# Per-layer depth of the weighted-row ring and its lookahead in the collect phase, with the scan buffers of the last layer laid over that ring

A Trainium2 kernel in raw Bass, reviewed for correctness before it was run.

## The reference

~~~python
import numpy as np
import jax
import jax.numpy as jnp
def _softmax(x, axis=-1):
    return jax.nn.softmax(x, axis=axis)
def _gelu(x):
    return jax.nn.gelu(x, approximate=True)
def _silu(x):
    return jax.nn.silu(x)
def _sigmoid(x):
    return jax.nn.sigmoid(x)
def _layernorm(x, axis=-1, eps=1e-05):
    m = jnp.mean(x, axis=axis, keepdims=True)
    v = jnp.var(x, axis=axis, keepdims=True)
    return (x - m) / jnp.sqrt(v + eps)
def _scatter_add(tgt, idx, src, axis=0):
    return tgt.at[idx].add(src)
def _segment_sum(src, seg, n):
    return jax.ops.segment_sum(src, seg, n)
kernel_name = 'mk_gnn_resnorm_d1_gnn_r8_e66906'
def setup_inputs(seed: int=0):
    np.random.seed(seed)
    _w = jnp.asarray
    def _rec_inputs():
        import jax
        import jax.numpy as jnp
        _gk = jax.random.key(seed)
        x = -6.415e-05 + 1 * jax.random.normal(jax.random.fold_in(_gk, 1), (2500, 512), jnp.float32)
        src = jax.random.randint(jax.random.fold_in(_gk, 2), (40000,), 0, 2500, jnp.int32)
        dst = jax.random.randint(jax.random.fold_in(_gk, 3), (40000,), 0, 2500, jnp.int32)
        _o = jnp.argsort(dst, stable=True)
        src = src[_o]
        dst = dst[_o]
        edge_type_10 = jax.random.randint(jax.random.fold_in(_gk, 12), (40000,), 0, 10, jnp.int32)
        edge_weight = 0.000747931 + 0.998196 * jax.random.normal(jax.random.fold_in(_gk, 13), (40000,), jnp.float32)
        return (x, src, dst, edge_type_10, edge_weight)
    x, src, dst, edge_type_10, edge_weight = _rec_inputs()
    def _L0_gnn_setup():
        import jax, jax.numpy as jnp
        import numpy as np
        N, E, H, D, C, L = (2500, 40000, 8, 64, 512, 2)
        def layer_norm(x, g, b, eps=1e-05):
            mu = x.mean(-1, keepdims=True)
            var = ((x - mu) ** 2).mean(-1, keepdims=True)
            return (x - mu) / jnp.sqrt(var + eps) * g + b
        key = jax.random.key(seed)
        ks = jax.random.split(key, 14)
        s = 0.02
        x = jax.random.normal(ks[0], (N, C), jnp.float32)
        edge_index = jax.random.randint(ks[1], (2, E), 0, N, jnp.int32)
        edge_type = jax.random.randint(ks[2], (E,), 0, 10, jnp.int32)
        edge_repre = jax.random.normal(ks[3], (E,), jnp.float32)
        Wq = jax.random.normal(ks[4], (L, C, C), jnp.float32) * s
        Wk = jax.random.normal(ks[5], (L, C, C), jnp.float32) * s
        Wv = jax.random.normal(ks[6], (L, C, C), jnp.float32) * s
        Ws = jax.random.normal(ks[7], (L, C, C), jnp.float32) * s
        bq = jnp.zeros((L, C), jnp.float32)
        bk = jnp.zeros((L, C), jnp.float32)
        bv = jnp.zeros((L, C), jnp.float32)
        bs = jnp.zeros((L, C), jnp.float32)
        W1 = jax.random.normal(ks[8], (C, 2 * C), jnp.float32) * s
        b1 = jnp.zeros((2 * C,), jnp.float32)
        W2 = jax.random.normal(ks[9], (2 * C, C), jnp.float32) * s
        b2 = jnp.zeros((C,), jnp.float32)
        ln_g = jnp.ones((C,), jnp.float32)
        ln_b = jnp.zeros((C,), jnp.float32)
        return {'x': x, 'edge_index': edge_index, 'edge_type': edge_type, 'edge_repre': edge_repre, 'Wq': Wq, 'bq': bq, 'Wk': Wk, 'bk': bk, 'Wv': Wv, 'bv': bv, 'Ws': Ws, 'bs': bs, 'W1': W1, 'b1': b1, 'W2': W2, 'b2': b2, 'ln_g': ln_g, 'ln_b': ln_b}
    _L0_gnn_all = _L0_gnn_setup()
    _L0_gnn_in = {k: v for k, v in _L0_gnn_all.items() if k in ('Wq', 'bq', 'Wk', 'bk', 'Wv', 'bv', 'Ws', 'bs', 'W1', 'b1', 'W2', 'b2', 'ln_g', 'ln_b')}
    del _L0_gnn_all
    return {'x': x, 'src': src, 'dst': dst, 'edge_type_10': edge_type_10, 'edge_weight': edge_weight, 'L0_gnn_Wq': _L0_gnn_in['Wq'], 'L0_gnn_bq': _L0_gnn_in['bq'], 'L0_gnn_Wk': _L0_gnn_in['Wk'], 'L0_gnn_bk': _L0_gnn_in['bk'], 'L0_gnn_Wv': _L0_gnn_in['Wv'], 'L0_gnn_bv': _L0_gnn_in['bv'], 'L0_gnn_Ws': _L0_gnn_in['Ws'], 'L0_gnn_bs': _L0_gnn_in['bs'], 'L0_gnn_W1': _L0_gnn_in['W1'], 'L0_gnn_b1': _L0_gnn_in['b1'], 'L0_gnn_W2': _L0_gnn_in['W2'], 'L0_gnn_b2': _L0_gnn_in['b2'], 'L0_gnn_ln_g': _L0_gnn_in['ln_g'], 'L0_gnn_ln_b': _L0_gnn_in['ln_b']}
def reference(x, src, dst, edge_type_10, edge_weight, L0_gnn_Wq, L0_gnn_bq, L0_gnn_Wk, L0_gnn_bk, L0_gnn_Wv, L0_gnn_bv, L0_gnn_Ws, L0_gnn_bs, L0_gnn_W1, L0_gnn_b1, L0_gnn_W2, L0_gnn_b2, L0_gnn_ln_g, L0_gnn_ln_b):
    import jax
    import jax.numpy as jnp
    def _L0_gnn_ref(x, edge_index, edge_type, edge_repre, Wq, bq, Wk, bk, Wv, bv, Ws, bs, W1, b1, W2, b2, ln_g, ln_b):
        import jax, jax.numpy as jnp
        import numpy as np
        N, E, H, D, C, L = (2500, 40000, 8, 64, 512, 2)
        def layer_norm(x, g, b, eps=1e-05):
            mu = x.mean(-1, keepdims=True)
            var = ((x - mu) ** 2).mean(-1, keepdims=True)
            return (x - mu) / jnp.sqrt(var + eps) * g + b
        src, dst = (edge_index[0], edge_index[1])
        enc = x
        scale = 1.0 / jnp.sqrt(jnp.float32(D))
        for l in range(L):
            q = (x @ Wq[l] + bq[l]).reshape(N, H, D)
            k = (x @ Wk[l] + bk[l]).reshape(N, H, D)
            v = (x @ Wv[l] + bv[l]).reshape(N, H, D)
            a = (q[dst] * k[src]).sum(-1) * scale
            amax = jax.ops.segment_max(a, dst, num_segments=N)
            amax = jnp.where(jnp.isfinite(amax), amax, 0.0)
            e = jnp.exp(a - amax[dst])
            denom = jax.ops.segment_sum(e, dst, num_segments=N)
            alpha = e / (denom[dst] + 1e-16)
            agg = jax.ops.segment_sum(alpha[:, :, None] * v[src], dst, num_segments=N).reshape(N, C)
            x = agg + (x @ Ws[l] + bs[l]) + enc
        x = layer_norm(x, ln_g, ln_b)
        x = jax.nn.relu(x @ W1 + b1) @ W2 + b2 + x
        x = layer_norm(x, ln_g, ln_b)
        return x + enc
    edge_index = jnp.stack([src, dst])
    x = _layernorm(x + _L0_gnn_ref(x, edge_index, edge_type_10, edge_weight, L0_gnn_Wq, L0_gnn_bq, L0_gnn_Wk, L0_gnn_bk, L0_gnn_Wv, L0_gnn_bv, L0_gnn_Ws, L0_gnn_bs, L0_gnn_W1, L0_gnn_b1, L0_gnn_W2, L0_gnn_b2, L0_gnn_ln_g, L0_gnn_ln_b), axis=-1)
    return x
_drawn_inputs = setup_inputs
def setup_inputs(seed=0):
    import zlib
    import numpy as np
    out = dict(_drawn_inputs(seed))
    spreads = {'L0_gnn_bq': (0.0, 0.8),
     'L0_gnn_bk': (0.0, 0.8),
     'L0_gnn_bv': (0.0, 0.1),
     'L0_gnn_bs': (0.0, 0.1),
     'L0_gnn_b1': (0.0, 0.542),
     'L0_gnn_b2': (0.0, 0.1),
     'L0_gnn_ln_g': (1.0, 0.2),
     'L0_gnn_ln_b': (0.0, 0.1)}
    factors = {'L0_gnn_Wq': 5.039, 'L0_gnn_Wk': 4.929}
    for name, (base, spread) in spreads.items():
        noise = np.random.default_rng([zlib.crc32(name.encode()), seed]).standard_normal(out[name].shape)
        drawn = base * np.exp(spread * noise) if base else spread * noise
        out[name] = jnp.asarray(drawn.astype(out[name].dtype))
    for name, factor in factors.items():
        out[name] = (out[name] * factor).astype(out[name].dtype)
    return out
~~~

## The kernel before

This version passed the check below.

Parts that the change does not touch are left out, as marked.

~~~python
import concourse.bass as bass
from concourse import mybir
from contextlib import ExitStack
F32 = mybir.dt.float32
F32R = mybir.dt.float32r
U8 = mybir.dt.uint8
BF16 = mybir.dt.bfloat16
I32 = mybir.dt.int32
ALU = mybir.AluOpType
ACT = mybir.ActivationFunctionType
AX = mybir.AxisListType
P = 128
NODES, EDGES, C, HEADS, LAYERS = 2500, 40000, 512, 8, 2
HID = 2 * C
D = C // HEADS
KC = C // P
FC = HID // P
BLOCKS = -(-NODES // P)
ROWS = BLOCKS * P
TPS = 2
SE = TPS * P
EDGE_ROWS = -(-EDGES // SE)
STEPS = EDGE_ROWS + BLOCKS - 1
TILES = STEPS * TPS
STEP_GROUPS = 2
TABLE = STEP_GROUPS * P
FINE_ROWS = -(-EDGES // P)
FINE = FINE_ROWS + BLOCKS - 1
FINE_GROUPS = -(-FINE // P)
FINE_TABLE = FINE_GROUPS * P
SCORE_STEPS = -(-FINE // TPS)
CHUNKS = P // HEADS
CT = -(-FINE // CHUNKS)
SCORED = CT * CHUNKS
SLOTS = CT * P
HALF = 8
TAIL = SCORE_STEPS % HALF
BODY = 2 * HALF
LISTED = STEPS + HALF
RING, V_RING = HALF, BODY
PRODS = 2
EVS = 4
HOT_STEPS, HOTS = 2, 4
PAIR = HOT_STEPS * SE
AGG = C + HEADS
XS = 4
LOCALS = 4
BIASES = 4
KEY_BIAS = slice(96, 98)
NONE = 255
OUTS = 3
SIDE = 3 * KC + 1
PER_STEP = -(-OUTS * SIDE // HALF)
BIG = 1e30
PAD_DST = 1 << 20
EPS = 1e-5
assert STEPS % BODY == 0 and STEPS <= TABLE and SCORED <= FINE_TABLE and SCORED == -(-SCORE_STEPS // HALF) * HALF * TPS
Q_BY = 5
assert all(-(-i * FINE_ROWS // BLOCKS) // TPS >= HALF * (i - 1) + Q_BY for i in range(1, BLOCKS))
class Shared:
    pass
class Phase:
    def __init__(self, nc, stack, tag):
        self.nc, self.stack, self.tag, self.sems = nc, stack, tag, []
    def sb(self, name, shape, dt=F32):
        return self.stack.enter_context(self.nc.sbuf_tensor(f"{self.tag}_{name}", shape, dt))
    def ps(self, name, shape):
        return self.stack.enter_context(self.nc.psum_tensor(f"{self.tag}_{name}", shape, F32))
    def sem(self, name):
        self.sems.append(self.nc.alloc_semaphore(f"{self.tag}_{name}"))
        return self.sems[-1]
    def give_back(self):
        self.nc.clear_and_free_semaphores(self.sems)
        self.nc.all_engine_barrier()
def chain(eng, sem):
    count = [0]
    def link(ins):
        count[0] += 1
        ins.then_inc(sem, 1)
        eng.wait_ge(sem, count[0])
    return link
def eight_values(nc, engine, row, n, largest):
    return nc.values_load_multi_w_load_instructions(
        row[0:1, bass.ds(n, HALF)], engines=[engine], min_val=0, max_val=largest,
# ... lines 85 to 113 left out
def first_keys(nc, k):
    with ExitStack() as stack:
        ph = Phase(nc, stack, "keys0")
        KS = 4
# ... lines 118 to 123 left out
        raw = ph.sb("raw", [P, 2, KC, C])
        flat_xt = lambda b, part: xt[:, b % XS, part].rearrange("p c n -> p (c n)")
        matrices = (k.Wk, k.Wq, k.Wv, k.Ws)
        split_at = (w_k, k.wq, k.w_v, k.w_skip)
        bias_rows = (k.bq, k.bv, k.bs)
        half = lambda i: slice(i * KC // 2, (i + 1) * KC // 2)
        cols = EDGE_ROWS * SE // P
        dst_i, dst_f = ph.sb("dst_i", [P, cols], I32), ph.sb("dst_f", [P, cols])
# ... lines 132 to 139 left out
        GROUPS_OF = (STEP_GROUPS, FINE_GROUPS)
        number = [ph.sb(f"number{u}", [P, n]) for u, n in enumerate(GROUPS_OF)]
        begun, active = ([ph.sb(f"{name}{u}", [P, n, BLOCKS]) for u, n in enumerate(GROUPS_OF)] for name in ("begun", "active"))
        WHAT = (4, 3)
# ... lines 144 to 150 left out
        local8 = ph.sb("local8", [P, FINE_GROUPS, P], U8)
        spare = 3 * SLOTS + 2
        def fine(n):
            return k.work[:, spare + n * FINE_TABLE:spare + (n + 1) * FINE_TABLE].rearrange("p (g e) -> p g e", e=P)
        assert spare + 6 * FINE_TABLE <= BLOCKS * AGG
        fine_src_i, fine_dst_i = fine(0).bitcast(I32), fine(1).bitcast(I32)
        fine_src, fine_dst, fine_local, key = fine(2), fine(3), fine(4), fine(5)
# ... lines 158 to 167 left out
        QUART = 512 // P
        QUARTS = -(-CT // QUART)
# ... lines 170 to 191 left out
        TABLES_AT, KEYS_AT, ENDS_AT, STEPS_AT = 11, 13, 16, 17
# ... lines 193 to 201 left out
        with nc.Block() as block:
            @block.sync
            def _(sp):
# ... lines 205 to 212 left out
                for b in range(BLOCKS):
# ... lines 214 to 234 left out
                    if b == BLOCKS - 2:
                        sp.wait_ge(fresh_known, 1)
                        sp.dma_start(k.fresh_d, fresh).then_inc(fresh_out, 16)
                sp.wait_ge(others_known, 1)
                sp.dma_start(k.others_d[0], of_first).then_inc(others_out, 16)
# ... lines 240 to 408 left out
            def _(dve):
# ... lines 410 to 434 left out
                SHIFTS = (SE.bit_length() - 1, P.bit_length() - 1)
# ... lines 436 to 552 left out
                def spread_keys():
                    v.tensor_copy(key8, by_chunk.unsqueeze(3).to_broadcast([P, CT, CHUNKS, HEADS])).then_inc(keys_ready, 1)
                def mark_starts():
                    dve.wait_ge(keys_copied, QUARTS)
# ... lines 557 to 559 left out
                def scale_starts():
                    v.tensor_scalar(fresh[:, 1:SLOTS], fresh[:, 1:SLOTS], -BIG, None, ALU.mult).then_inc(fresh_known, 1)
                    v.tensor_copy(ends[:, 0:1], key_s[:, 0:1])
                    link(v.tensor_copy(ends[:, 1:2], key_s[:, SLOTS - 1:SLOTS]))
# ... lines 564 to 667 left out
def score(nc, k, layer):
    with ExitStack() as stack:
# ... lines 670 to 678 left out
        if later:
            with ExitStack() as early:
                early.enter_context(nc.sbuf_tensor("score_pad", [P, BLOCKS * 2 * C - 2 * KC * C], F32))
                w_raw = early.enter_context(nc.sbuf_tensor("score_w_raw", [P, 2, KC, C], F32))
# ... lines 683 to 705 left out
        FULL = (BLOCKS - 1) // 2
        PAIRS = HALF // HOT_STEPS
        assert FULL * 2 + 1 == BLOCKS - 1 and SCORE_STEPS == BLOCKS * HALF + TAIL and TAIL % HOT_STEPS == 0 and 2 < TAIL < HALF
        with nc.Block() as block:
            @block.gpsimd
            def _(pool):
                gather_rows(nc, k, pool, k.k_d, rows, k.src_t[:], index, 1, first_index,
                            lambda half, turn, times: pool.wait_ge(index_ready, half + 1), asked, k.k_in, [multiplied], SCORE_STEPS)
            @block.sync
            def _(sp):
# ... lines 716 to 725 left out
                def store_skip(half, place):
                    node = first_node(place)
                    sp.wait_ge(skip_done, half + 1)
                    sp.dma_start(k.skip_d[layer][bass.ds(node, P), :], skip[:]).then_inc(skip_stored, 16)
                def locals_of(half, slots):
                    for i in slots:
# ... lines 732 to 751 left out
                def load_matrix(i):
                    sp.dma_start(w_raw[:, i], matrices[i][layer].rearrange("(c p) n -> p c n", p=P)).then_inc(w_raw_in[i], 16)
                load_xt(first_node(0), 0)
                load_local(0, 0)
# ... lines 756 to 784 left out
            def _(pe):
# ... lines 786 to 803 left out
                def body(it, sides):
                    for h in range(len(sides)):
# ... lines 806 to 808 left out
                        for s in range(HALF if len(sides) == 2 else TAIL):
# ... lines 810 to 812 left out
                            if s % HOT_STEPS == 0:
                                pe.wait_ge(hot_ready, PAIRS * half + s // HOT_STEPS + 1)
                            if s == Q_BY and sides[h] == "all":
                                pe.wait_ge(q_split, half + 2)
# ... lines 817 to 840 left out
            def _(dve):
# ... lines 842 to 872 left out
                def body(it, sides, weights=False):
                    for h in range(len(sides)):
                        half = 2 * it + h
                        n = BODY * it + HALF * h
                        ends = len(sides) == 1
                        steps = TAIL if ends else HALF
                        step = None
                        for s in range(steps):
                            before, step = step, dve.snap(n + (s + RING + 1))
                            multiply(step, s, half + 1)
                            if s == 0 and not ends:
                                nc.vector.tensor_copy(index[:, 1 - h, :], sources[:, bass.ds((half + 1) * HALF * TPS, HALF * TPS)]
                                                      ).then_inc(index_ready, 1)
# ... lines 886 to 903 left out
            def _(act):
# ... lines 905 to 917 left out
                                         ).then_inc(hot_ready, 1)
                def weight_high(i):
                    act.wait_ge(w_raw_in[i], 16)
                    nc.scalar.activation(split_at[i][0][:], w_raw[:, i], ACT.Copy).then_inc(w_hi, 1)
                one_hot(0, 0, 0, 1)
                q_hi(0)
                one_hot(1, 1, 1, 1)
                if later:
                    weight_high(0)
                def body(it, sides, weights=False):
                    ends = len(sides) == 1
                    for s in range(TAIL if ends else BODY):
                        half = 2 * it + s // HALF
                        n = BODY * it + s
                        if s % HOT_STEPS == HOT_STEPS - 1 and not (ends and s >= TAIL - 2 * HOT_STEPS + 1):
                            ahead = s % HALF // HOT_STEPS + 2
                            act.wait_ge(multiplied, n + RING + 1)
                            one_hot(PAIRS * half + ahead, ahead % LOCALS, ahead % 2, half + ahead // LOCALS + 1)
                        if weights and s == 0:
                            weight_high(1)
                        if s % HALF == 2 and sides[s // HALF][0]:
                            q_hi(half + 1)
                        if s % HALF == 6 and sides[s // HALF][1]:
                            take_v(half)
                if later:
                    body(0, ((True, True), (True, True)), True)
                with act.Fori(1 if later else 0, FULL) as it:
                    body(it, ((True, True), (True, True)))
                body(FULL, ((True, True), (False, True)))
                body(FULL + 1, ((False, False),))
        ph.give_back()
def soften_collect(nc, k, layer):
    more = layer + 1 < LAYERS
    with ExitStack() as stack:
        ph = Phase(nc, stack, f"coll{layer}")
        seeds = [ph.sb(f"seeds{i}", [1, HEADS, CHUNKS]) for i in range(2)]
        carry = [ph.sb(f"carry{i}", [1, HEADS, CHUNKS]) for i in range(2)]
        carry_ch = [ph.sb(f"carry_ch{i}", [1, CHUNKS, HEADS]) for i in range(2)]
        carry_col = ph.sb("carry_col", [P, 2])
        rows = ph.sb("rows", [P, V_RING, TPS, C])
        TURNS = 2 * V_RING // HALF
        index = ph.sb("index", [P, TURNS, HALF * TPS], I32)
        with ExitStack() as early:
            others = [early.enter_context(nc.sbuf_tensor(f"coll{layer}_others{i}", [P, SLOTS], F32)) for i in range(2)]
        hot = ph.sb("hot", [P, HOTS, HOT_STEPS * TPS, P])
        ev = ph.sb("ev", [P, EVS, TPS, AGG])
        e_now = ph.sb("e_now", [P, 2, HALF * TPS, HEADS])
        assert HOTS * HOT_STEPS * TPS * P + EVS * TPS * AGG + 2 * HALF * TPS * HEADS >= 2 * SLOTS
        src_up = ph.sb("src_up", [P, TILES], I32)
        local_up = ph.sb("local_up", [P, LISTED * TPS])
        block_up, order_up = ph.sb("block_up", [1, STEPS], I32), ph.sb("order_up", [1, BLOCKS], I32)
        score_up = ph.sb("score_up", [1, STEPS], I32)
        inv = ph.sb("inv", [P, HEADS])
        with ExitStack() as early:
            fresh, fwd, bwd = (early.enter_context(nc.sbuf_tensor(f"coll{layer}_{n}", [P, w], F32))
                               for n, w in (("fresh", SLOTS + 1), ("fwd", SLOTS), ("bwd", SLOTS)))
        if more:
            w_k = [ph.sb(f"w_k_{part}", [P, KC, C], F32R) for part in ("hi", "lo")]
            with ExitStack() as once:
                raw = once.enter_context(nc.sbuf_tensor("coll_raw", [P, 2, KC // 2, C], F32))
                rows_raw = once.enter_context(nc.sbuf_tensor("coll_rows_raw", [BIASES, C], F32))
                rows_hi, rows_lo = (once.enter_context(nc.sbuf_tensor(f"coll_rows_{part}", [BIASES, C], F32R)) for part in ("hi", "lo"))
            xt = ph.sb("xt", [P, 2, 2, KC, P], F32R)
            x, skip = ph.sb("x", [P, C]), ph.sb("skip", [P, C])
            k_out = ph.sb("k_out", [P, 2, C])
            flat_xt = lambda u, part: xt[:, u, part].rearrange("p c n -> p (c n)")
            half_rows = lambda i: slice(i * KC // 2, (i + 1) * KC // 2)
            matrices, split_at = (k.Wk, k.Wq), (w_k, k.wq)
            bias_rows = (k.bq, k.bv, k.bs, k.bk)
        banks = ph.ps("banks", [P, 8, 512])
        flat_banks = banks[:].rearrange("p b n -> p (b n)")
        big, small, cols = flat_banks[:, 0:6 * 512], banks[:, 6, 0:2 * P], banks[:, 6, 2 * P:2 * P + 2]
        n_sums = 2 if more else 3
        sums = [banks[:, 2 * i:2 * i + 2, 0:AGG // 2] for i in range(n_sums)]
        sum_slots = [s % n_sums for s in range(BODY)]
        if BODY % n_sums:
            sum_slots[BODY - 1] = 1
        def steps_since(s):
            return next(d for d in range(1, BODY + 1) if sum_slots[(s - d) % BODY] == sum_slots[s])
        out_ps, xt_ps = [banks[:, 4, :], banks[:, 5, :]], banks[:, 6, :]
        e_ps = banks[:, 7, 0:2 * HALF * TPS * HEADS].rearrange("p (u t h) -> p u t h", u=2, h=HEADS)
        iota_ps = banks[:, 7, 512 - P:512]
        sorted_out, turned = ph.sem("sorted_out"), ph.sem("turned")
        ends_ready, ends_turned = ph.sem("ends_ready"), ph.sem("ends_turned")
        carry_ready, carry_turned = ph.sem("carry_ready"), ph.sem("carry_turned")
        first_met, max_known, others_in = ph.sem("first_met"), ph.sem("max_known"), ph.sem("others_in")
        less_max, raised, back, steps = ph.sem("less_max"), ph.sem("raised"), ph.sem("back"), ph.sem("steps")
        e_known, cleared, fresh_in = ph.sem("e_known"), ph.sem("cleared"), ph.sem("fresh_in")
        gathered_before = layer * STEPS // V_RING
        sources_turned, first_index = ph.sem("sources_turned"), ph.sem("first_index")
        index_in = [ph.sem(f"index_in{i}") for i in range(TURNS)]
        asked = ph.sem("asked")
        tables_up = ph.sem("tables_up")
        hot_ready, ev_dve, ev_act = ph.sem("hot_ready"), ph.sem("ev_dve"), ph.sem("ev_act")
        summed, added = ph.sem("summed"), ph.sem("added")
        e_taken, e_placed = ph.sem("e_taken"), ph.sem("e_placed")
        if more:
            raw_in = [ph.sem("raw_in0"), ph.sem("raw_in1")]
            w_hi, w_lo = ph.sem("w_hi"), ph.sem("w_lo")
# ... lines 1017 to 1020 left out
        LOOPS = STEPS // BODY
        HALVES = STEPS // HALF
        READY = 3
        assert all(-(-STEPS * (j + 1) // (BLOCKS * HALF)) <= j + READY for j in range(BLOCKS - 1)) and HALVES == BLOCKS - 1 + READY
        FIRST = READY // 2 + 1
        scores = k.edge[:, 1:SCORED + 1, :].rearrange("p (c g) h -> p g c h", g=CT)
        flat = lambda x: x[:].rearrange("p h c -> p (h c)")
        flip = lambda x: x[:, ::-1]
        QUART = 4
        QUARTS = -(-CT // QUART)
        back_bank = lambda n: big[:, n % 4 * 512:(n % 4 + 1) * 512]
        def wait_from(eng, sem, count):
            if not isinstance(count, int) or count > 0:
                eng.wait_ge(sem, count)
        def node_block(eng, j):
            return eng.value_load(order_up[0:1, bass.ds(j, 1)], min_val=0, max_val=BLOCKS - 1)
        with nc.Block() as block:
            @block.gpsimd
            def _(pool):
                nc.gpsimd.tensor_copy(src_up[:].rearrange("p (s t) -> p s t", t=TPS), k.step_src[:, ::-1, :]).then_inc(sources_turned, 1)
                pool.wait_ge(sources_turned, 1)
                gather_rows(nc, k, pool, k.v_d, rows, src_up[:], index, TURNS - 1, first_index,
                            lambda half, turn, times: pool.wait_ge(index_in[turn], 16 * (times + 1)), asked, k.v_in, [ev_dve], STEPS)
            @block.sync
            def _(sp):
                n = HALF * TPS
                sp.dma_start(fresh[:], k.fresh_d).then_inc(fresh_in, 16)
                for i in range(2):
                    sp.dma_start(others[i][:], k.others_d[i]).then_inc(others_in, 16)
                def load(half, turn):
                    sp.dma_start(index[:, turn, :], src_up[:, bass.ds(half * n, n)]).then_inc(index_in[turn], 16)
                def load_when_free(half, turn):
                    sp.wait_ge(ev_dve, V_RING + HALF * (half - TURNS + 1))
                    load(half, turn)
                def load_raw(m, i):
                    w = matrices[m][layer + 1].rearrange("(c p) n -> p c n", p=P)
                    sp.dma_start(raw[:, i], w[:, half_rows(i)]).then_inc(raw_in[i], 16)
                def first_node(j):
                    return sp.snap(node_block(sp, j) * P)
                def load_skip(j):
                    node = first_node(j)
                    wait_from(sp, x_ready, j)
                    sp.dma_start(skip[:], k.skip_d[layer][bass.ds(node, P), :]).then_inc(skip_in, 16)
                def store_xt(j, u):
                    node = first_node(j)
# ... lines 1066 to 1072 left out
                def blocks_in(half, turn):
                    if not isinstance(half, int) or half < HALVES - READY:
                        load_when_free(half + READY, (turn + READY) % TURNS)
                    store_xt(half - 4, turn % 2)
                    if not isinstance(half, int) or half > 4:
                        store_k(half - 5, (turn + 1) % 2)
                    load_skip(half - 2)
# ... lines 1080 to 1082 left out
                load(TURNS - 1, TURNS - 1)
                if not more:
                    with sp.Fori(1, HALVES // TURNS) as it:
                        for turn in range(TURNS):
# ... lines 1087 to 1089 left out
                else:
# ... lines 1091 to 1093 left out
                    for i, b in enumerate(bias_rows):
                        sp.dma_start(rows_raw[i:i + 1, :], b[layer + 1:layer + 2, :]).then_inc(rows_in, 16)
                    for i in range(2):
                        sp.wait_ge(w_lo, i + 1)
# ... lines 1098 to 1124 left out
            def _(pe):
# ... lines 1126 to 1130 left out
                nc.tensor.matmul(small[0:1, 0:P], fwd[:, SLOTS - 1:SLOTS], k.ident[:], start=True, stop=True)
                nc.tensor.matmul(small[0:1, P:2 * P], bwd[:, 0:1], k.ident[:], start=True, stop=True).then_inc(ends_turned, 1)
                pe.wait_ge(carry_ready, 1)
                for i in range(2):
# ... lines 1135 to 1159 left out
                def body(it, turns, products):
                    for s in range(BODY):
                        n = BODY * it + s
                        h = s // HALF
                        if s % HOT_STEPS == 0:
                            pe.wait_ge(hot_ready, BODY // HOT_STEPS * it + s // HOT_STEPS + 1)
                        step = pe.snap(n + (V_RING + 1))
                        pe.wait_ge(ev_dve, step)
# ... lines 1168 to 1170 left out
                        else:
                            pe.wait_ge(added, n + (V_RING + 1 + n_sums - steps_since(s)))
                        for t in range(TPS):
                            m = hot[:, s // HOT_STEPS % HOTS, (s % HOT_STEPS) * TPS + t, :]
# ... lines 1175 to 1196 left out
            def _(dve):
                dve.sem_inc(ev_dve, V_RING)
                link = chain(dve, steps)
                v = nc.vector
                scan = lambda out, flags, data, first: v.tensor_tensor_scan(out, flags, data, first, ALU.add, ALU.max)
                before, after = fresh[:, 0:SLOTS], fresh[:, 1:SLOTS + 1]
                v.tensor_copy(fwd[:].rearrange("p (g c h) -> p g c h", g=CT, h=HEADS), scores).then_inc(sorted_out, 1)
                for t in seeds:
                    v.memset(t[:], -BIG)
# ... lines 1206 to 1212 left out
                dve.wait_ge(fresh_in, 16)
                link(scan(fwd[:], before, big[:, 0:SLOTS], -BIG))
                scan(flip(bwd), flip(after), flip(fwd), -BIG).then_inc(ends_ready, 1)
                dve.wait_ge(ends_turned, 1)
                a, b = slice(1, CHUNKS), slice(0, CHUNKS - 1)
                last_f = small[0:1, 0:P].rearrange("p (c h) -> p h c", h=HEADS)
                first_b = small[0:1, P:2 * P].rearrange("p (c h) -> p h c", h=HEADS)
                link(v.tensor_tensor(seeds[0][:, :, a], last_f[:, :, b], k.seed_f[:, :, a], ALU.add))
                link(v.tensor_tensor(seeds[1][:, :, b], first_b[:, :, a], k.seed_b[:, :, b], ALU.add))
# ... lines 1222 to 1229 left out
                for n in range(QUARTS + 2):
                    if n < QUARTS:
                        at = quarters[n]
                        v.scalar_tensor_tensor(bwd[:, at], others[0][:, at], carry_col[:, 0:1], bwd[:, at], ALU.add, ALU.max
                                               ).then_inc(first_met, 1)
                    if 0 < n <= QUARTS:
                        at = quarters[n - 1]
                        dve.wait_ge(first_met, n)
                        v.scalar_tensor_tensor(bwd[:, at], others[1][:, at], carry_col[:, 1:2], bwd[:, at], ALU.add, ALU.max
                                               ).then_inc(max_known, 1)
                    if n > 1:
                        at = quarters[n - 2]
                        dve.wait_ge(max_known, n - 1)
                        v.tensor_tensor(fwd[:, at], big[:, at], bwd[:, at], ALU.subtract).then_inc(less_max, 1)
                def one_hot(pair, slot):
                    n = HOT_STEPS * TPS
                    nc.vector.tensor_tensor(hot[:, slot], iota_ps.unsqueeze(1).to_broadcast([P, n, P]),
                                            local_up[:, bass.ds(pair * n, n)].unsqueeze(2).to_broadcast([P, n, P]),
                                            ALU.is_equal).then_inc(hot_ready, 1)
                def place_e(half, u):
                    dve.wait_ge(e_taken, half + 1)
                    nc.vector.tensor_copy(e_ps[:, u], e_now[:, u]).then_inc(e_placed, 1)
                def weigh(n, s, times, half):
                    if s % HALF == 0:
                        dve.wait_ge(e_placed, half + 1)
                    dve.wait_ge(k.v_in[s % V_RING], 16 * TPS * (gathered_before + times))
                    nc.vector.tensor_tensor(
                        ev[:, s % EVS, :, 0:C].rearrange("p t (h d) -> p t h d", d=D),
                        rows[:, s % V_RING].rearrange("p t (h d) -> p t h d", d=D),
                        e_ps[:, s // HALF, s % HALF * TPS:(s % HALF + 1) * TPS, :].unsqueeze(3).to_broadcast([P, TPS, HEADS, D]),
                        ALU.mult).then_inc(ev_dve, 1)
                def block_sums(node_block):
                    return k.work[:, bass.ds(node_block * AGG, AGG)]
                def add(n, s, own):
                    at = block_sums(own).rearrange("p (b n) -> p b n", b=2)
                    dve.wait_ge(summed, n + EVS + 1)
                    dve.wait_ge(added, n + (V_RING + n_sums))
                    nc.vector.tensor_tensor(at, at, sums[sum_slots[s]], ALU.add).then_inc(added, 1)
                def weight_low(m, i):
                    dve.wait_ge(w_hi, 2 * m + i + 1)
                    hi, lo = (part[:, half_rows(i)] for part in split_at[m])
                    v.tensor_tensor(lo, raw[:, i], hi.bitcast(F32), ALU.subtract).then_inc(w_lo, 1)
                def rows_low():
                    dve.wait_ge(rows_high, 1)
                    v.tensor_tensor(rows_lo[:], rows_raw[:], rows_hi[:].bitcast(F32), ALU.subtract).then_inc(rows_split, 1)
                def assemble(j, own, part):
                    sums_at, total = (block_sums(own)[:, at] for at in (slice(0, C), slice(C, AGG)))
                    if part == 0:
                        v.tensor_scalar(inv[:], total, 1e-16, None, ALU.add).then_inc(x_steps, 1)
                        dve.wait_ge(x_steps, 3 * j + 1)
                        v.reciprocal(inv[:], inv[:]).then_inc(x_steps, 1)
                    elif part == 1:
                        dve.wait_ge(x_steps, 3 * j + 2)
                        wait_from(dve, x_turned, j)
                        v.tensor_tensor(x[:].rearrange("p (h d) -> p h d", h=HEADS), sums_at.rearrange("p (h d) -> p h d", h=HEADS),
                                        inv[:].unsqueeze(2).to_broadcast([P, HEADS, D]), ALU.mult).then_inc(x_steps, 1)
                    else:
                        dve.wait_ge(x_steps, 3 * j + 3)
                        dve.wait_ge(skip_in, 16 * (j + 1))
                        v.tensor_tensor(x[:], x[:], skip[:], ALU.add).then_inc(x_ready, 1)
                def low_part(j, u):
                    dve.wait_ge(hi_ready, j + 1)
                    v.tensor_tensor(flat_xt(u, 1), xt_ps, flat_xt(u, 0).bitcast(F32), ALU.subtract).then_inc(lo_ready, 1)
                dve.sem_inc(summed, EVS)
                dve.sem_inc(added, V_RING + n_sums)
                if more:
                    dve.sem_inc(lo_ready, 1)
                dve.wait_ge(tables_up, 1)
                dve.wait_ge(less_max, QUARTS)
                one_hot(0, 0)
                one_hot(1, 1)
                dve.wait_ge(cleared, 1)
                place_e(0, 0)
                weigh(0, 0, 1, 0)
                weigh(1, 1, 1, 0)
                for pair in range(2, HOTS - 1):
                    one_hot(pair, pair)
                def body(it, last, blocks, weights):
                    for s in range(BODY):
                        n = BODY * it + s
                        h, at = s // HALF, s % HALF
                        if not (last and s >= BODY - 2):
                            weigh(n + 2, (s + 2) % BODY, it + (s + 2) // V_RING + 1, 2 * it + (s + 2) // HALF)
                        if blocks[h] and last and s == BODY - 1:
                            low_part(2 * it + h - READY, 1 - h)
                        if at == 0:
                            owners = eight_values(nc, mybir.EngineType.DVE, block_up, n, BLOCKS - 1)
                        add(n, s, owners[at])
                        pair = s // HOT_STEPS
                        if s % HOT_STEPS == HOT_STEPS - 1 and not (last and pair + HOTS - 1 >= BODY // HOT_STEPS):
                            one_hot(BODY // HOT_STEPS * it + pair + HOTS - 1, (pair + HOTS - 1) % HOTS)
                        if at == 5 and not (last and h == 1):
                            place_e(2 * it + h + 1, 1 - h)
                        if weights and at in (2, 4):
                            weight_low(h, at // 2 - 1)
                        if weights and s == 6:
                            rows_low()
                        if blocks[h]:
                            j = 2 * it + h - READY
                            if at == 1:
                                dve.wait_ge(added, HALF * (2 * it + h) + (V_RING + n_sums))
                                own = node_block(dve, j)
                                assemble(j, own, 0)
                            if at in (2, 3):
                                assemble(j, own, at - 1)
                            if at == 7 and not (last and h == 1):
                                low_part(j, 1 - h)
                if not more:
                    with dve.Fori(0, LOOPS - 1) as it:
                        body(it, False, (False, False), False)
                    body(LOOPS - 1, True, (False, False), False)
                else:
                    body(0, False, (False, False), True)
                    body(1, False, (False, True), False)
                    with dve.Fori(2, LOOPS - 1) as it:
                        body(it, False, (True, True), False)
                    body(LOOPS - 1, True, (True, True), False)
                    j = BLOCKS - 1
                    dve.wait_ge(added, STEPS + V_RING + n_sums)
                    own = node_block(dve, j)
                    for part in range(3):
                        assemble(j, own, part)
                    low_part(j, 1)
            @block.scalar
            def _(act):
                act.sem_inc(ev_act, V_RING)
                nc.scalar.activation(k.work[:], k.ones[:, 0:1].to_broadcast([P, BLOCKS * AGG]), ACT.Copy, scale=0.0
                                     ).then_inc(cleared, 1)
                for n in range(QUARTS + 1):
                    if n < QUARTS:
                        at = slice(n * QUART * P, min((n + 1) * QUART, CT) * P)
                        act.wait_ge(less_max, n + 1)
                        nc.scalar.activation(bwd[:, at], fwd[:, at], ACT.Exp, scale=float(D) ** -0.5).then_inc(raised, 1)
                    if n > 0:
                        g = (n - 1) * QUART
                        m = min(QUART, CT - g)
                        act.wait_ge(back, n)
                        nc.scalar.activation(scores[:, g:g + m],
                                             back_bank(n - 1)[:, 0:m * P].rearrange("p (g c h) -> p g c h", g=m, h=HEADS),
                                             ACT.Copy).then_inc(e_known, 1)
                def entries(half):
# ... lines 1371 to 1390 left out
                def body(it, last, highs, takes, weights):
                    for s in range(BODY):
                        n = BODY * it + s
                        h, at = s // HALF, s % HALF
                        half = 2 * it + h
                        if at == 0:
                            act.wait_ge(e_taken, half + 1)
                        act.wait_ge(summed, n + 1)
                        nc.scalar.activation(ev[:, s % EVS, :, C:AGG], e_now[:, h, at * TPS:(at + 1) * TPS, :], ACT.Copy
                                             ).then_inc(ev_act, 1)
                        if at == 1 and not (last and h == 1):
                            wait_from(act, e_placed, half)
                            next_entries = entries(half + 1)
                        if 1 <= at <= 4 and not (last and h == 1):
                            for i in (2 * at - 2, 2 * at - 1):
                                take_e(1 - h, i, next_entries[i])
# ... lines 1407 to 1419 left out
                none = (False, False)
                if not more:
                    with act.Fori(0, LOOPS - 1) as it:
                        body(it, False, none, none, False)
                    body(LOOPS - 1, True, none, none, False)
                else:
                    body(0, False, none, none, True)
                    body(1, False, none, none, False)
# ... lines 1428 to 1441 left out
def finish(nc, k):
    GB = 4
    GROUPS = BLOCKS // GB
    GN = GB * P
    ZS = 4
    with ExitStack() as stack:
# ... lines 1448 to 1465 left out
        PIECES = 4
        with ExitStack() as early:
            raw_t = early.enter_context(nc.sbuf_tensor("mlp_raw", [P, PIECES, KC, C], F32))
# ... lines 1469 to 1487 left out
        with nc.Block() as block:
# ... lines 1489 to 1737 left out
            def _(pe):
# ... lines 1739 to 1752 left out
                def hidden(g):
# ... lines 1754 to 1762 left out
                    for f in range(2 if g == 0 else 0, FC):
# ... lines 1764 to 1768 left out
                        split_product(nc, h_ps[f % 2][:], lambda c: w1[0][:, c, f * P:(f + 1) * P],
                                      lambda c: w1[1][:, c, f * P:(f + 1) * P], lambda c: yt_hi[:, c, :],
                                      lambda c: yt_lo[:, c, :], range(KC)).then_inc(h_product, 1)
                def result(g, i):
                    b = GB * g + i
# ... lines 1774 to 1794 left out
def graph_attention(nc, x, src, dst, Wq, bq, Wk, bk, Wv, bv, Ws, bs, W1, b1, W2, b2, ln_g, ln_b, out):
# ... lines 1796 to 1799 left out
    k.k_d, k.v_d = (nc.dram_tensor(n, [ROWS, C], F32).ap() for n in ("k_rows", "v_rows"))
    k.skip_d = [nc.dram_tensor(f"skip_rows{layer}", [ROWS, C], F32).ap() for layer in range(LAYERS)]
    k.others_d = [nc.dram_tensor(f"other_segments{i}", [P, SLOTS], F32).ap() for i in range(2)]
    k.fresh_d = nc.dram_tensor("segment_starts", [P, SLOTS + 1], F32).ap()
    k.xt_d = nc.dram_tensor("x_turned", [ROWS, 2 * C], F32).ap()
    k.local_d = nc.dram_tensor("local_dst", [FINE_TABLE * P], U8).ap()
# ... lines 1806 to 1834 left out
_WEIGHTS = ["Wq", "bq", "Wk", "bk", "Wv", "bv", "Ws", "bs", "W1", "b1", "W2", "b2", "ln_g", "ln_b"]
def kernel(**inputs):
# ... lines 1837 to 1849 left out
    args = {n: nc.dram_tensor(f"in_{n}", a.shape, mybir.dt.from_np(a.dtype), kind="ExternalInput").ap()
            for n, a in arrays.items()}
    out = nc.dram_tensor("out_0", (NODES, C), F32, kind="ExternalOutput").ap()
# ... lines 1853 to 1856 left out
~~~

## The change

The collect phase multiplies gathered value rows by their softmax numerators into a ring `ev` that the TensorEngine sums. The change makes ring depth and lookahead per layer: 4 slots with 3 steps ahead in layer 0, and 8 slots with 6 ahead in layer 1, so the Vector engine runs further in front of the matmuls. In layer 1 the larger ring is paid for by placing `fresh` and `fwd` in the early area under `hot`, `ev`, `e_now` and a pad called `beyond`. The copy of the next half's numerators into PSUM moves to the step just before the lookahead needs them.

~~~diff
--- before.py
+++ after.py
@@ -38,9 +38,9 @@
 BODY = 2 * HALF
 LISTED = STEPS + HALF
 RING, V_RING = HALF, BODY
 PRODS = 2
-EVS = 4
+EV_SLOTS, WEIGH_AHEAD = (4, 8), (3, 6)
 HOT_STEPS, HOTS = 2, 4
 PAIR = HOT_STEPS * SE
 AGG = C + HEADS
 XS = 4
@@ -956,22 +956,31 @@
         carry_col = ph.sb("carry_col", [P, 2])
         rows = ph.sb("rows", [P, V_RING, TPS, C])
         TURNS = 2 * V_RING // HALF
         index = ph.sb("index", [P, TURNS, HALF * TPS], I32)
+        EVS, AHEAD = EV_SLOTS[layer], WEIGH_AHEAD[layer]
+        assert BODY % EVS == 0 and AHEAD < EVS
         with ExitStack() as early:
-            others = [early.enter_context(nc.sbuf_tensor(f"coll{layer}_others{i}", [P, SLOTS], F32)) for i in range(2)]
+            early_sb = lambda name, w, early=early: early.enter_context(nc.sbuf_tensor(f"coll{layer}_{name}", [P, w], F32))
+            others = [early_sb(f"others{i}", SLOTS) for i in range(2)]
+            if not more:
+                fresh, fwd = early_sb("fresh", SLOTS + 1), early_sb("fwd", SLOTS)
         hot = ph.sb("hot", [P, HOTS, HOT_STEPS * TPS, P])
         ev = ph.sb("ev", [P, EVS, TPS, AGG])
         e_now = ph.sb("e_now", [P, 2, HALF * TPS, HEADS])
-        assert HOTS * HOT_STEPS * TPS * P + EVS * TPS * AGG + 2 * HALF * TPS * HEADS >= 2 * SLOTS
+        if not more:
+            ph.sb("beyond", [P, 2 * P])
+        assert HOTS * HOT_STEPS * TPS * P + EVS * TPS * AGG + 2 * HALF * TPS * HEADS + (0 if more else 2 * P) >= (2 if more else 4) * SLOTS + 1
         src_up = ph.sb("src_up", [P, TILES], I32)
         local_up = ph.sb("local_up", [P, LISTED * TPS])
         block_up, order_up = ph.sb("block_up", [1, STEPS], I32), ph.sb("order_up", [1, BLOCKS], I32)
         score_up = ph.sb("score_up", [1, STEPS], I32)
         inv = ph.sb("inv", [P, HEADS])
         with ExitStack() as early:
-            fresh, fwd, bwd = (early.enter_context(nc.sbuf_tensor(f"coll{layer}_{n}", [P, w], F32))
-                               for n, w in (("fresh", SLOTS + 1), ("fwd", SLOTS), ("bwd", SLOTS)))
+            early_sb = lambda name, w, early=early: early.enter_context(nc.sbuf_tensor(f"coll{layer}_{name}", [P, w], F32))
+            if more:
+                fresh, fwd = early_sb("fresh", SLOTS + 1), early_sb("fwd", SLOTS)
+            bwd = early_sb("bwd", SLOTS)
         if more:
             w_k = [ph.sb(f"w_k_{part}", [P, KC, C], F32R) for part in ("hi", "lo")]
             with ExitStack() as once:
                 raw = once.enter_context(nc.sbuf_tensor("coll_raw", [P, 2, KC // 2, C], F32))
@@ -1299,27 +1308,27 @@
                 one_hot(0, 0)
                 one_hot(1, 1)
                 dve.wait_ge(cleared, 1)
                 place_e(0, 0)
-                weigh(0, 0, 1, 0)
-                weigh(1, 1, 1, 0)
+                for n in range(AHEAD):
+                    weigh(n, n, 1, 0)
                 for pair in range(2, HOTS - 1):
                     one_hot(pair, pair)
                 def body(it, last, blocks, weights):
                     for s in range(BODY):
                         n = BODY * it + s
                         h, at = s // HALF, s % HALF
-                        if not (last and s >= BODY - 2):
-                            weigh(n + 2, (s + 2) % BODY, it + (s + 2) // V_RING + 1, 2 * it + (s + 2) // HALF)
+                        if not (last and s >= BODY - AHEAD):
+                            weigh(n + AHEAD, (s + AHEAD) % BODY, it + (s + AHEAD) // V_RING + 1, 2 * it + (s + AHEAD) // HALF)
                         if blocks[h] and last and s == BODY - 1:
                             low_part(2 * it + h - READY, 1 - h)
                         if at == 0:
                             owners = eight_values(nc, mybir.EngineType.DVE, block_up, n, BLOCKS - 1)
                         add(n, s, owners[at])
                         pair = s // HOT_STEPS
                         if s % HOT_STEPS == HOT_STEPS - 1 and not (last and pair + HOTS - 1 >= BODY // HOT_STEPS):
                             one_hot(BODY // HOT_STEPS * it + pair + HOTS - 1, (pair + HOTS - 1) % HOTS)
-                        if at == 5 and not (last and h == 1):
+                        if at == HALF - AHEAD - 1 and not (last and h == 1):
                             place_e(2 * it + h + 1, 1 - h)
                         if weights and at in (2, 4):
                             weight_low(h, at // 2 - 1)
                         if weights and s == 6:
~~~

## The check

The check is the build for the chip, then a run in the instruction-level simulator with its race detector on. The run must end, and the outputs must be finite and agree with the reference within bounds. The ways it can end:

A. it passes
B. a data race: two accesses to the same memory (SBUF, PSUM or DRAM) that nothing orders, a PSUM bank conflict among them
C. a semaphore race: a wait that different increments can meet, or an increment or clear that is not ordered with a wait and can change what the wait sees
D. deadlock or hang: instructions wait on each other for ever, whether the build finds the cycle, the simulator stops, or the run times out
E. NaN or inf turns up in an output or on the way
F. wrong values: finite, but they differ from the reference by more than the check allows
G. a read of memory that was never written or still holds another tile's data, or an access out of bounds
H. the build refuses the kernel: no space, an operand or instruction that the hardware rules do not allow, or a check of the builder such as low-precision accumulation
I. the chip stops the program with an error

## The review, before the run

Constants: STEPS = 176, BODY = 16, LOOPS = 11, HALVES = 22, SLOTS = 2688, AGG = 520, QUARTS = 6.

**Overlay in layer 1 (highest risk).** The early area is `others` 0..5376, `fresh` to 8065 and `fwd` to 10753 words, padding not counted. Over it lie `hot` 0..2048, `ev` to 10368, `e_now` to 10624 and `beyond` to 10880. The new assert holds (10880 >= 10753). The 127 spare words absorb padding of the odd-sized `fresh`, so `src_up`, which GpSimd writes at once, stays clear. `bwd` remains outside.

- `others` and `fresh` are read only by the Vector engine, before the last `less_max`. ACT passes `act.wait_ge(less_max, n + 1)` for all six quarters before any write to `ev` or `e_now`. DVE waits `less_max, QUARTS` before `one_hot(0, 0)`.
- `fwd` is also read by PE (ended by `ends_turned`) and by the ACT `Exp`. DVE overwrites its start with `weigh(5, ...)`: slot 5 spans 7248..8288. That follows `place_e(0, 0)`, which waits `e_taken`. ACT takes entries only after its `back` waits, and those follow `raised`, so the Exp reads are ordered before the write.
- `e_now` covers `fwd` words 2296..2552. Its writer is ACT, after the same `back` waits. Nothing writes `beyond`.

**Ring reuse.** Before `weigh(n + AHEAD)`, the last DVE wait on `summed` is in `add(n - 1)`, `dve.wait_ge(summed, n + EVS + 1)`, which proves that PE step n-1 is complete. Layer 0 reuses the slot of step n+3-4 = n-1, which is tight but covered. Layer 1 reuses that of n+6-8 = n-2. ACT's `summed >= n + 1` with EVS preloaded means that step n-EVS is done. Both depths divide BODY, so `s % EVS` stays consistent across trips.

**Counts.** The prologue issues AHEAD weighs. The loop skips the last AHEAD, so the total is 176. `times` equals (n+AHEAD)//16 + 1, which matches the 16-deep `v_in` ring. `half` reaches 2*it + 2 at s + AHEAD = 21, which is correct. In the prologue only s = 0 waits on `e_placed`.

**`place_e`.** The first weigh of the next half falls at `at` = HALF - AHEAD, which is 5 in layer 0 and 2 in layer 1. The copy now runs at 4 and 1, one step earlier. By then weighs have reached 8H+7, so no later weigh reads the `e_ps` half being overwritten, that of H-1, and the wait on `summed` in `add` covers the earlier weighs, since PE waits on `ev_dve` before each step. Bank 7 is used by DVE alone in the loop. `e_placed` still counts one per half, and ACT's `wait_from(act, e_placed, half)` still guards `e_now` reuse.

**Deadlock (least trusted: the moved wait against ACT code that is not shown).** `place_e(H + 1)` needs ACT's takes at `at` = 4.

- Layer 0: `add(8H+4)` has just completed, so PE did step 8H+4. PE needed ACT's `ev` copy for that step, so every earlier ACT wait has passed. Only the takes remain, and they precede ACT's optional work in that step.
- Layer 1: ACT must reach 8H+4, needing `summed >= 8H+5`, which is 8H-3 real steps. DVE already holds 8H+2. The `highs`, `takes` and weights branches are off.
- At layer 0, it = 0, `weight_low(0, 1)` now follows `place_e(1)`. ACT's first-half `weight_high` calls need only the first raw loads, so no cycle forms.

Gathers and index loads key on `ev_dve`. Lookahead 6 is well inside the 16-row ring and the four index turns.

**Build.** Layer 1 shrinks: `ev` and `beyond` add 4416 words, while 5377 leave the later early block. Layer 0 addresses are unchanged. The lambdas bind `early` by default argument, and `fresh`, `fwd` and `bwd` are defined on both branches. The global `EVS` is gone; all visible uses are inside `soften_collect`.

**Numerics.** Operands and summation order are unchanged. Every `ev` and `e_now` byte read is rewritten after the overlay.

A 89%, B 4%, C 1%, D 3%, E 0.5%, F 1%, G 0.5%, H 1%, I 0%.
Forecast: A

## The result

The version failed with a data race.

~~~text
RaceCondition: Single-core race (core 0)
WRITE(coll1_e_now) without proper synchronization with prior op READ(coll1_e_now) which is Activation instruction #920, but this WRITE is only synchronized with Activation instructions through #919.
Prior Instruction I-14251 : ACT Activation wait:S[coll1_summed]>=R[Activation_tmp_14248] out=[dt.float32@coll1_ev_set+5712:[[8320, 128], [520, 2], [1, 8]]] in=[dt.float32@coll1_e_now_set+80:[[256, 128], [1, 16]], 0, 1, 0] func=ActivationFunctionType.Copy  update:S[coll1_ev_act]++1
Current Instruction I-14338 : ACT TensorCopy out=[dt.float32@coll1_e_now_set+80:[[256, 128], [1, 16]]] in=[dt.float32@graph_edge_set:R[Activation_tmp_14343][[2704, 128], [1, 16]]] 
~~~

## The repair

A later version passed the same check. Against the failing version:

~~~diff
--- before.py
+++ after.py
@@ -1403,18 +1403,20 @@
                         h, at = s // HALF, s % HALF
                         half = 2 * it + h
                         if at == 0:
                             act.wait_ge(e_taken, half + 1)
                         act.wait_ge(summed, n + 1)
                         nc.scalar.activation(ev[:, s % EVS, :, C:AGG], e_now[:, h, at * TPS:(at + 1) * TPS, :], ACT.Copy
                                              ).then_inc(ev_act, 1)
                         if at == 1 and not (last and h == 1):
                             wait_from(act, e_placed, half)
+                            if EVS > HALF // 2:
+                                act.wait_ge(ev_act, V_RING + HALF * half)
                             next_entries = entries(half + 1)
                         if 1 <= at <= 4 and not (last and h == 1):
                             for i in (2 * at - 2, 2 * at - 1):
                                 take_e(1 - h, i, next_entries[i])
                         if weights and at in (1, 3):
                             weight_high(h, at // 2)
                         if weights and s == 5:
                             rows_up()
                         if highs[h] and at == 0:
~~~

## Why

**The two accesses.** Both belong to the Scalar engine, in layer 1 of the collect phase. The read is the copy of numerators into the denominator columns:

`nc.scalar.activation(ev[:, s % EVS, :, C:AGG], e_now[:, h, at * TPS:(at + 1) * TPS, :], ACT.Copy`

The write is `take_e(1 - h, i, next_entries[i])`, which fills the other half of `e_now` for the next eight steps.

**Placing them in the loop.** One `ev` slot is 2 × 520 = 1040 words, and 5 × 1040 + 512 = 5712, so the read fills slot 5. One step of `e_now` is 16 words, and offset 80 is step 5 of half 0. The read is therefore at s = 5. The write hits the same 16 words, so u = 0 and i = 5. That is `2 * at - 1` with at = 3 and h = 1, or s = 11. In the last body, takes with h = 1 are skipped, so the write belongs to the `Fori` body, and its latest prior read is s = 5 of the same trip.

**What ordered them before.** Only indirect evidence did. `summed` is preloaded by `dve.sem_inc(summed, EVS)`, so `act.wait_ge(summed, n + 1)` proves matmul step n - EVS complete. PE reads the columns ACT wrote, so that step presumably waited for ACT's copy; PE's wait on `ev_act` is in left-out lines.

At position `at` of half H, steps of half H-1 are proved as follows:

- EVS = 4 proves up to position at + 4. The takes need 2·at - 1, which is 1, 3, 5, 7 for at = 1..4. The proof gives 5, 6, 7, 8, so every take was covered.
- EVS = 8 proves only up to position at, that is 1, 2, 3, 4. From at = 2 on this is too little.

A second wait, `act.wait_ge(e_taken, half + 1)` at `at == 0`, adds some cover. It shows that the takes made at position 4 of the previous half are done, and with them ACT's copies up to position 4. So i = 3 and i = 4 are still covered. The first uncovered take is i = 5, followed by 6 and 7.

The message fits this exactly. If the last take of position 4 carries the `e_taken` increment, it is Activation #919, and the copy of position 5 that follows it is #920. Between the two, the visible layer 1 code has the wait on `summed` and no further activation or copy.

`wait_from(act, e_placed, half)` does not help. It shows that the Vector engine's `place_e` has read that half of `e_now`, and says nothing of ACT's own later copies.

By hand, half 0 writes the u = 1 side, which ACT has not yet read in this layer. The first uncovered write is thus in trip 0 at s = 11. The message itself does not name a trip.

**The repair.** The lines are:

`if EVS > HALF // 2:`
`    act.wait_ge(ev_act, V_RING + HALF * half)`

`ev_act` starts at V_RING = 16 and gains one per step, so the wait passes only when all copies of steps 0 to 8·half - 1 are complete. That is the whole previous half, and it stands before the first take. It waits only on earlier ACT instructions, so it cannot form a cycle. It supplies the missing order directly and does not merely hide the report. The `if` leaves layer 0, with EVS = 4, as it was.

**What has nothing to do with it.** The overlay of `fresh` and `fwd`, `beyond`, the changed weigh counts and the earlier `place_e` all stay in the passing version. The deeper ring alone removed the order.

**Not settled.** `take_e` and PE's wait on `ev_act` are not printed, so the instruction that carries `e_taken` and the PE link are inferred, from the numbers and from the earlier version having passed.

## On a chip

Probably only the checker objects: both accesses are on ScalarE, whose queue the Trainium skill's "PSUM — Partial Sum Buffer" calls strict FIFO, and by the code several other ACT instructions lie between the read and the write. FIFO issue does not prove completion, and the Trainium skill's "VectorE: DVE Perf Modes" measures a same-engine read-after-write going stale without a semaphore on VectorE, but nothing shown measures a write after a read on ScalarE. No chip run is shown.

## The review in hindsight

The review missed the fault and gave B 4%. The step that went wrong is "`e_placed` still counts one per half, and ACT's `wait_from(act, e_placed, half)` still guards `e_now` reuse." It took one reader for all readers. The wait on `e_placed` shows that the Vector engine's copy into `e_ps` is done, not that ACT's later copies from the same half are. ACT itself reads the same half of `e_now` in each of eight steps, by the printed `nc.scalar.activation(ev[:, s % EVS, :, C:AGG], e_now[:, h, ...` line.

The review already held the needed fact: "ACT's `summed >= n + 1` with EVS preloaded means that step n-EVS is done." It applied it to the slots of `ev` and to the deadlock count, but not to `e_now`. Applied to `e_now`, at s = 11 with EVS = 8 it gives step 3, while `take_e` for i = 5 overwrites what step 5 read. With EVS = 4 it gives step 7. ACT's copy, its waits in the loop and the take positions `2 * at - 2, 2 * at - 1` were printed, so this could be counted before any run. `e_taken` at `at == 0` raises the proof to step 4 at most, which is still short.

The review's checks of the overlay, the weigh counts and the moved `place_e` agree with the repaired version, which keeps all three and passes.

## What to carry to other kernels

When a ring gets deeper, a wait on a semaphore preloaded with the depth proves less, unless its count grows by the same amount (here `summed >= n + 1` proves less, while `summed >= n + EVS + 1` does not). List all buffers whose reuse leaned on that wait, not only the ring itself, and recount each with the new depth. For a reused buffer name every reader, the writing engine's own earlier reads included, because the race detector here asked for proof that such a read had completed.
